# A change to a kernel

A Trainium2 kernel in raw Bass. Each change is traced through the code before it is run; then its result is given, and at the end why.

## The inputs

From the reference program:

~~~python
kernel_name = 'mk_gnn_resnorm_d1_gnn_r32_6c48cc'
~~~

The reference program's inputs, by name, type and shape:

~~~text
x: float32 [3125, 128]
src: int32 [100000]
dst: int32 [100000]
L0_gnn_Wq: float32 [2, 128, 128]
L0_gnn_bq: float32 [2, 128]
L0_gnn_Wk: float32 [2, 128, 128]
L0_gnn_bk: float32 [2, 128]
L0_gnn_Wv: float32 [2, 128, 128]
L0_gnn_bv: float32 [2, 128]
L0_gnn_Wo: float32 [2, 128, 128]
L0_gnn_bo: float32 [2, 128]
L0_gnn_Wpos: float32 [2, 128, 128]
L0_gnn_bpos: float32 [2, 128]
L0_gnn_Wdeg: float32 [2, 1, 128]
L0_gnn_bdeg: float32 [2, 128]
L0_gnn_ln1_g: float32 [2, 128]
L0_gnn_ln1_b: float32 [2, 128]
L0_gnn_ln2_g: float32 [2, 128]
L0_gnn_ln2_b: float32 [2, 128]
L0_gnn_W1: float32 [2, 128, 512]
L0_gnn_b1: float32 [2, 512]
L0_gnn_W2: float32 [2, 512, 128]
L0_gnn_b2: float32 [2, 128]
~~~

## The kernel

This version passes the check below. Parts that the changes do not touch are left out, as marked.

~~~python
import math
import numpy as np
import concourse.bass as bass
from concourse import mybir
from contextlib import ExitStack
F32 = mybir.dt.float32
BF16 = mybir.dt.bfloat16
I32 = mybir.dt.int32
ALU = mybir.AluOpType
ACT = mybir.ActivationFunctionType
AX = mybir.AxisListType
N, E, D, H, L, FF = 3125, 100000, 128, 8, 2, 512
HD = D // H
P = 128
NT = -(-N // P)
NLAST = N - (NT - 1) * P
GC = 8
GE = GC * P
WHOLE = E // GE
SECOND = GE // 2
FIRST = E - WHOLE * GE - SECOND
NG = WHOLE + 2
MW = D + H
SLOTS = 4
ROWS = 3
TURN = 2 * ROWS
UN = 5
TURN_OF_DVE = 4
NU = NT // UN
FC = FF // P
LO = 64
HI = -(-N // (2 * LO)) * 2
ER = E // P
EREST = E - P * ER
HB = 28
NHB = -(-E // (P * HB))
EC = NHB * HB
HOTS = 3
ROWS_AT = 3
FOLD_AT = 5
STATS_AT = 3
SCALES_AT = 5
QKV_AT = 9
ZT_BY = NHB - 3
EARLY_KV = 8
EARLY_AT = NHB - EARLY_KV
TAB_PIECES = (0, 6, 12, 18, 22, NT)
FIRST_SLOT, SLOT_END = 18, 42
NSLOT = SLOT_END - FIRST_SLOT
TAIL = 1
PAD = 16
EPS = 1e-5
CLIP = 50.0
SCALE = float(HD) ** 0.5
MEAN_DEG = (E + N) / N
TOFF = 32
FAR = 1 << 20
MAXPAIRS = NG * NT
WORD_BITS = 12
WORD = 1 << WORD_BITS
assert MAXPAIRS + TOFF < WORD and MAXPAIRS * WORD < 1 << 24
assert 2 * SLOT_END % TURN == 0 and 2 * SLOT_END + 10 < NG and 2 * FIRST_SLOT % TURN_OF_DVE == 0 and 2 * SLOT_END % TURN_OF_DVE == 0 and 2 * PAD >= NSLOT and NT % UN == 0 and 0 < FIRST <= SECOND and HB % 2 == 0 and ER < EC and NG % SLOTS == 3
def gnn_program(nc, x_d, src_d, dst_d, W, out_d):
    ctx = ExitStack()
    with ctx:
        def sb(name, shape, dt=F32):
            return ctx.enter_context(nc.sbuf_tensor(name, shape, dt))
        def sem(name):
            return ctx.enter_context(nc.semaphore(name))
        def spread(ap, axis, n):
            new = ap.unsqueeze(axis)
            shape = list(new.shape)
            shape[axis] = n
            return new.broadcast_to(shape)
        def sems(name, n=L):
            return [sem(f"{name}{i}") for i in range(n)]
        x = sb("x", [P, NT, D])
        qkv = sb("qkv", [P, NT, 3 * D])
# ... lines 79 to 87 left out
        hotT = sb("hotT", [P, 2, GE], BF16)
# ... lines 89 to 144 left out
        def row_buf(k, dt=F32):
            return kv_flat[0:NG, k * GE:(k + 1) * GE].bitcast(dt) if dt != F32 else kv_flat[0:NG, k * GE:(k + 1) * GE]
# ... lines 147 to 157 left out
        def carve(at, *shape):
            names = " ".join(f"d{k}" for k in range(len(shape)))
            sizes = {f"d{k}": n for k, n in enumerate(shape)}
            return qf[:, at:at + math.prod(shape)].rearrange(f"p ({names}) -> p {names}", **sizes)
        hot_lo = [carve(i * LO * HB, HB, LO) for i in range(HOTS)]
        hot_hi = [carve(HOTS * LO * HB + i * HI * HB, HB, HI) for i in range(HOTS)]
        lo_ref = sb("lo_ref", [P, LO // 2, 2], BF16)[:, :, :]
        count_bufs = [kv_flat[:, 3 * GE + i * EC:3 * GE + (i + 1) * EC] for i in range(3)]
        lo_i, hi_i = (buf.bitcast(I32) for buf in count_bufs[0:2])
        src_lo = count_bufs[2].bitcast(BF16).rearrange("p (c two) -> p c two", two=2)
        src_hi = hotT[:, :, :].rearrange("p b e -> p (b e)")[:, 0:2 * EC].rearrange("p (c two) -> p c two", two=2)
        src_ci = prod[:, 0:EC].bitcast(I32)
        zT_all = acc[:, :, 0:D]
        self_dots, self_ok, self_clip, self_scores = (
            msg[:, 0, :, :].rearrange("p c n -> p (c n)")[:, k * NT * H:(k + 1) * NT * H] for k in range(4))
        hid_slot = sb("hid_slot", [P, FF])
        ag, agT, x2, x3, z1T, z2, z2T = ([one[:, :]] for one in one_of_each.values())
        z1 = [z[:, 0, :]]
        x2_of = [x2[0], x2_odd[:, :]]
        hid = [hid_slot[:, :]]
        ps = ctx.enter_context(nc.psum_tensor("ps", [P, 8, 512], F32))
        qd = ps[:, 0:2, :].rearrange("p b n -> p (b n)")
        agg = ps[:, 2, 0:MW]
        lanes = ps[:, 3, 0:P]
        shares = ps[:, 7, 0:GC * H].rearrange("p (c h) -> p c h", h=H)
        cnt = ps[:, 4, 0:2 * HI]
        tp_first = [ps[:, u, 0:P] for u in range(2)]
        kv_banks = (2, 3, 5, 6, 0, 1)
        kv_first = ([ps[:, kv_banks[t // 2], t % 2 * 2 * D:(t % 2 + 1) * 2 * D] for t in range(EARLY_KV)] +
                    [ps[:, kv_banks[(t - EARLY_KV + 4) % 6], 0:2 * D] for t in range(EARLY_KV, NT)])
        def bank(b, n):
            return ps[:, b, 0:n]
        in_slot = {"agT": bank(5, P), "o": bank(5, P), "z1T": bank(5, P), "h": [ps[:, 6, c * P:(c + 1) * P] for c in range(FC)],
                   "y": bank(6, P), "z2T": bank(4, P), "qkv": bank(4, 3 * D)}
        in_tail = {"agT": bank(7, P), "o": bank(1, P), "z1T": bank(7, P), "h": [bank(2 + c, P) for c in range(FC)],
                   "y": bank(0, P), "z2T": bank(7, P), "kv": bank(3, 2 * D), "q": bank(6, D)}
        q_first = [ps[:, t // 4 % 4, t % 4 * D:(t % 4 + 1) * D] for t in range(NT)]
        kv_tab = [nc.dram_tensor(f"kv_tab{l}", [NT * P, 2 * D], F32) for l in range(L)]
        out_tab = nc.dram_tensor("out_tab", [NT * P, D], F32)
        pad_clear = sem("pad_clear")
        rows_clear = sem("rows_clear")
        refs_done = sem("refs_done")
        consts = sem("consts")
        src_in = sem("src_in")
        edges_in = sem("edges_in")
        x_clear = sem("x_clear")
        x_in = sem("x_in")
        raw_in = sems("raw_in")
        kept_in = sems("kept_in")
        chain = sem("chain")
        src_rows = sem("src_rows")
        rows_T = sem("rows_T")
        cols_read = sem("cols_read")
        hot_ready = sem("hot_ready")
        hot_used = sem("hot_used")
# ... lines 213 to 251 left out
        prod_done = sems("prod_done")
# ... lines 253 to 255 left out
        exp_done = sems("exp_done")
# ... lines 257 to 264 left out
        agT_ps = sems("agT_ps")
# ... lines 266 to 296 left out
        NCONST = 14
        RAW_LOADS = 16
        KEPT_LOADS = 4
        def pair_words(eng, base):
            read = {}
            def word(d):
                if d not in read:
                    w = eng.value_load(pair_tab[0:1, bass.ds(base + d + 2, 1)], min_val=0, max_val=MAXPAIRS * WORD + WORD - 1)
                    least = 0 if isinstance(base, int) and base + d < 0 else 1
                    read[d] = (eng.snap((w >> WORD_BITS).with_bounds(min_val=least, max_val=MAXPAIRS)),
                               eng.snap((w & (WORD - 1)).with_bounds(min_val=1, max_val=MAXPAIRS + TOFF)))
                return read[d]
            return word
        def tile_of(eng, pr, shift):
            return eng.snap((pr + TOFF - shift).with_bounds(min_val=0, max_val=NT - 1))
        def after(eng, semaphore, n):
            if not isinstance(n, int) or n > 0:
                eng.wait_ge(semaphore, n)
        def chunks_of(g):
            return -(-edges_of(g)[1] // P) if isinstance(g, int) else GC
        def edges_of(g):
            row = NG - 1 - g
            return ((0, FIRST), (FIRST, SECOND))[row] if row < 2 else (FIRST + SECOND + (row - 2) * GE, GE)
        def runs(slot, back):
            return slot is not None and (not isinstance(slot, int) or 0 <= slot - back < NSLOT)
        def slot_at(g):
            return g // 2 - FIRST_SLOT
        def slot_tile(eng, j):
            t = eng.value_load(slot_tab[0:1, bass.ds(j, 1)], min_val=0, max_val=NT - 1)
            return eng.snap(t.with_bounds(min_val=0, max_val=NT - 1))
        def tail_start(eng):
            t = eng.value_load(slot_tab[0:1, NSLOT:NSLOT + 1], min_val=0, max_val=NT - TAIL)
            return eng.snap(t.with_bounds(min_val=0, max_val=NT - TAIL))
        def settle(eng):
            eng.wait_ge(consts, NCONST)
        def wait_for_number(eng, semaphore, n):
            eng.wait_ge(semaphore, n)
            eng.sem_inc(numbers_read, 1)
        def slots_less_tiles(eng):
            return eng.value_load(slot_tab[0:1, NSLOT + 1:NSLOT + 2], min_val=NSLOT - NT + TAIL, max_val=NSLOT)
        def early_number(eng, done):
            return eng.snap(done + slots_less_tiles(eng))
        def early_tile(eng, done):
            return eng.snap((NT - 1 - done).with_bounds(min_val=0, max_val=NT - 1))
        def tail_number(eng):
            return eng.snap(slots_less_tiles(eng) + (NT - TAIL))
        def at(t):
            return bass.ds(t, 1)
        def transposed_by(k):
            return 0 if k <= QKV_AT else min(NT, -(-NT * (k - QKV_AT) // (ZT_BY - QKV_AT)))
# ... lines 347 to 360 left out
                def load(to, what, done=raw_in):
                    sp.dma_start(to, what).then_inc(done[l], 16)
# ... lines 363 to 383 left out
                def store(t, s):
                    if l < L - 1:
                        to = kv_tab[l + 1][t * P:(t + 1) * P, :] if isinstance(t, int) else kv_tab[l + 1][bass.ds(t * P, P), :]
                        sp.dma_start(to, qkv[:, at(t), D:3 * D].rearrange("p o d -> p (o d)")).then_inc(row_out[l], 16)
                    else:
                        to = out_d[t * P:(t + 1) * P, :] if isinstance(t, int) else out_tab[bass.ds(t * P, P), :]
                        sp.dma_start(to, z2[s]).then_inc(row_out[l], 16)
                def stored(n):
                    if not isinstance(n, int) or n > 0:
                        wait_for_number(sp, row_out[l], 16 * n)
                def ready(n):
                    wait_for_number(sp, next_done if l < L - 1 else z2_done[l], n)
# ... lines 396 to 426 left out
        def _(pool):
# ... lines 428 to 454 left out
            for l in range(L):
# ... lines 456 to 461 left out
                for g in range(NG):
# ... lines 463 to 467 left out
                    for c in range(chunks_of(g)):
                        pool.indirect_dma_start(kv[:, u, c, :], None, kv_tab[l][:, :],
                                                bass.IndirectOffsetOnAxis(ap=src_idx[:, c, at(g)], axis=0)).then_inc(kv_in[l][u], 16)
        @block.scalar
        def _(act):
            links = [0]
            def link(ins):
                links[0] += 1
                ins.then_inc(act_chain, 1)
                act.wait_ge(act_chain, links[0])
            def stats_sd():
                act.wait_ge(mv_done, 3)
                nc.scalar.activation(sd[:, :], var[:, :], ACT.Sqrt, bias=eps_col[:, :]).then_inc(sd_done, 1)
            def normalise(t):
                after(act, tp_done, t - UN + 1)
                nc.scalar.activation(z[:, t % UN, :], x[:, t, :], ACT.Identity,
                                     bias=nmr[:, at(t)], scale=rstd[:, at(t)]).then_inc(z_done, 1)
# ... lines 485 to 497 left out
            def fold_cols(l):
                act.wait_ge(f_ps, 3 * l + 1)
                nc.scalar.activation(posT, ps[:, 5, 0:P], ACT.Copy).then_inc(f_act, 1)
                link(nc.scalar.activation(cvec[:, 0:1], ps[:, 5, P:P + 1], ACT.Identity, bias=vecs[:, l, 4:5]))
                link(nc.scalar.activation(cvec[:, 1:2], cvec[:, 0:1], ACT.Identity, bias=vecs[:, l, 5:6]))
                nc.scalar.activation(c_bc, shared[:, :], ACT.Copy, scale=cvec[:, 1:2])
                nc.scalar.activation(wd_bc, ones[:, :], ACT.Copy, scale=vecs[:, l, 6:7]).then_inc(f_act, 1)
            def fold_scaled(l):
                act.wait_ge(f_ps, 3 * l + 2)
                nc.scalar.activation(w_scaled, ps[:, 6, 0:3 * D], ACT.Copy, scale=vecs[:, l, 0:1]).then_inc(f_act, 1)
            def fold_kept(l):
                act.wait_ge(f_ps, 3 * l + 3)
                nc.scalar.activation(wfold[:, l, :], ps[:, 7, 0:3 * D], ACT.Copy)
                nc.scalar.activation(degw[:, l, :], ps[:, 5, 0:3 * D], ACT.Copy)
                nc.scalar.activation(b1f[:, l, :], ps[:, 6, 0:FC], ACT.Copy)
                nc.scalar.activation(w1g[:, l, :], w1, ACT.Copy, scale=vecs[:, l, 2:3]).then_inc(f_done, 1)
# ... lines 514 to 526 left out
            for l in range(L):
                def copy_agT(n, s, banks):
                    act.wait_ge(agT_ps[l], n + 1)
                    nc.scalar.activation(agT[s], banks["agT"], ACT.Copy).then_inc(agT_done[l], 1)
                def inverse_root(n, s, which, moments, log, scale):
                    act.wait_ge(moments, n + 1)
                    nc.scalar.activation(spot[:, s, which, 8:9], spot[:, s, which, 7:8], ACT.Ln, bias=eps_col[:, :]).then_inc(log, 1)
                    act.wait_ge(log, n + 1)
                    nc.scalar.activation(spot[:, s, which, 9:10], spot[:, s, which, 8:9], ACT.Exp, scale=-0.5).then_inc(scale, 1)
                def scale_x2(n, s):
                    inverse_root(n, s, 0, x2_moments[l], x2_log[l], x2_scale[l])
                def scale_x3(n, s):
                    inverse_root(n, s, 1, x3_moments[l], x3_log[l], x3_scale[l])
                def copy_z1T(n, s, banks):
                    act.wait_ge(z1T_ps[l], n + 1)
                    nc.scalar.activation(z1T[s], banks["z1T"], ACT.Copy).then_inc(z1T_done[l], 1)
                def gelu(n, s, banks):
                    act.wait_ge(h_ps[l], n + 1)
                    for c in range(FC):
                        last = nc.scalar.activation(hid[s][:, c * P:(c + 1) * P], banks["h"][c], ACT.Gelu, bias=b1f[:, l, c:c + 1])
                    last.then_inc(h_done[l], 1)
                def copy_z2T(n, s, banks):
                    if l < L - 1:
                        act.wait_ge(z2T_ps, n + 1)
                        nc.scalar.activation(z2T[s], banks["z2T"], ACT.Identity, bias=1.0).then_inc(z2T_done, 1)
                def gelu_only():
                    nc.scalar.preload_act_table_set("gelu_and_others")
                def log_and_exp():
                    nc.scalar.preload_act_table_set("natural_log_exp_and_others")
# ... lines 556 to 558 left out
                for i in range(NU):
                    tb = slice(UN * i, UN * i + UN)
                    if l == 0:
                        act.wait_ge(qkv_done, UN * i + UN)
                    nc.scalar.activation(q_parts[:, tb, 0:D], qkv[:, tb, 0:D], ACT.Copy).then_inc(q_part[0], 1)
                for i in range(NU):
                    tb = slice(UN * i, UN * i + UN)
# ... lines 566 to 573 left out
                def one_hots(word, d, r, n):
                    a = word(d - 1)[0]
                    b, shift = word(d)
                    act.wait_ge(rows_in[l][r], 16 * (n + 1))
                    with act.Fori(a, b) as pr:
                        t = tile_of(act, pr, shift)
                        act.wait_ge(hotT_ready[l], pr + 1)
                        nc.scalar.activation(dist[:, :], dst_rows[:, r, :], ACT.Abs, bias=neg_node[:, at(t)]).then_inc(dist_done[l], 1)
                        act.wait_ge(dist_done[l], pr + 1)
                        act.wait_ge(hotT_used[l], pr + 1)
                        nc.scalar.activation(hotT[:, bass.ds(pr % 2, 1), :], dist[:, :], ACT.Relu, bias=1.0, scale=-1.0).then_inc(hotT_ready[l], 1)
                def weights(u, g):
                    act.wait_ge(att_done[l], g + 1)
                    nch = chunks_of(g)
                    scores = att[:, 0:nch * H].rearrange("p (c h) -> p c h", h=H)
                    nc.scalar.activation(msg[:, u % 2, 0:nch, D:MW], scores, ACT.Exp, scale=1.0 / SCALE)
                    nc.scalar.activation(shares[:, 0:nch, :], scores, ACT.Exp, scale=1.0 / SCALE).then_inc(exp_done[l], 1)
                act.wait_ge(self_att, l + 1)
                nc.scalar.activation(acc[:, :, D:MW], self_scores.rearrange("p (t h) -> p t h", h=H), ACT.Exp,
                                     scale=1.0 / SCALE).then_inc(self_exp, 1)
                word = pair_words(act, 0)
                one_hots(word, 0, 0, 0)
                if l == 0:
                    fold_kept(1)
                one_hots(word, 1, 1, 0)
                def edge_group(word, d, g, u, r, n, slot=None):
                    even, odd = (slot is not None and u % 2 == k for k in (0, 1))
                    if even and runs(slot, 1):
                        copy_z1T(slot - 1, 0, in_slot)
                    if even and runs(slot, 2):
                        scale_x3(slot - 2, 0)
                    weights(u, g)
                    if odd and runs(slot, 0):
                        scale_x2(slot, 0)
                    if even and runs(slot, 1):
                        gelu_only()
                        gelu(slot - 1, 0, in_slot)
                    if even and runs(slot, 2):
                        copy_z2T(slot - 2, 0, in_slot)
                    if even and runs(slot, 0):
                        copy_agT(slot, 0, in_slot)
                    if even and runs(slot, 1):
                        log_and_exp()
                    if not isinstance(g, int) or g + 2 < NG:
                        one_hots(word, d + 2, r, n)
                for g in range(TURN):
                    edge_group(word, g, g, g, (g + 2) % ROWS, (g + 2) // ROWS)
                with act.Fori(1, 2 * FIRST_SLOT // TURN) as i:
                    word = pair_words(act, TURN * i)
                    for u in range(TURN):
                        edge_group(word, u, TURN * i + u, u, (u + 2) % ROWS, TURN // ROWS * i + (u + 2) // ROWS)
                word = pair_words(act, 0)
                for g in range(2 * FIRST_SLOT, 2 * FIRST_SLOT + TURN):
                    edge_group(word, g, g, g, (g + 2) % ROWS, (g + 2) // ROWS, slot=slot_at(g))
                with act.Fori(2 * FIRST_SLOT // TURN + 1, 2 * SLOT_END // TURN) as i:
                    word = pair_words(act, TURN * i)
                    number = act.snap((TURN // 2 * i - FIRST_SLOT).with_bounds(min_val=TURN // 2, max_val=NSLOT - TURN // 2))
                    for u in range(TURN):
                        edge_group(word, u, TURN * i + u, u, (u + 2) % ROWS, TURN // ROWS * i + (u + 2) // ROWS, slot=number + u // 2)
                word = pair_words(act, 0)
# ... lines 634 to 658 left out
        def _(dve):
            links = [0]
            def link(ins):
                links[0] += 1
                ins.then_inc(chain, 1)
                dve.wait_ge(chain, links[0])
            def tile_stats(t):
                nc.vector.bn_stats(stats[:, at(t), :], x[:, at(t), :]).then_inc(st_done, 1)
            def variance():
                dve.wait_ge(st_done, NT)
                nc.vector.tensor_tensor(half_gap[:, :], stats[:, :, 1], stats[:, :, 4], ALU.subtract)
                nc.vector.tensor_tensor(mean2[:, :], stats[:, :, 1], stats[:, :, 4], ALU.add)
                nc.vector.tensor_tensor(sq_dev[:, :], stats[:, :, 2], stats[:, :, 5], ALU.add).then_inc(mv_done, 1)
                dve.wait_ge(mv_done, 1)
                nc.vector.scalar_tensor_tensor(out=gap2[:, :], in0=half_gap[:, :], scalar=0.25, in1=half_gap[:, :],
                                               op0=ALU.mult, op1=ALU.mult).then_inc(mv_done, 1)
                dve.wait_ge(mv_done, 2)
                nc.vector.scalar_tensor_tensor(out=var[:, :], in0=sq_dev[:, :], scalar=1.0 / D, in1=gap2[:, :],
                                               op0=ALU.mult, op1=ALU.add).then_inc(mv_done, 1)
            def scales():
                dve.wait_ge(sd_done, 1)
                nc.vector.reciprocal(rstd[:, :], sd[:, :]).then_inc(rstd_done, 1)
                dve.wait_ge(rstd_done, 1)
                link(nc.vector.scalar_tensor_tensor(out=nmr[:, :], in0=mean2[:, :], scalar=-0.5, in1=rstd[:, :],
                                                    op0=ALU.mult, op1=ALU.mult))
                nc.vector.tensor_scalar(nmr[:, :], nmr[:, :], 1.0, None, ALU.add).then_inc(nmr_done, 1)
# ... lines 685 to 696 left out
            def hot_block(k):
                dve.wait_ge(hot_used, k + 1)
                for hots, parts, n in ((hot_lo, src_lo, LO), (hot_hi, src_hi, HI)):
                    last = nc.vector.tensor_tensor(hots[k % HOTS].rearrange("p c (n two) -> p c n two", two=2),
                                                   spread(lo_ref[:, 0:n // 2, :], 1, HB),
                                                   spread(parts[:, k * HB:(k + 1) * HB, :], 2, n // 2), ALU.is_equal)
                last.then_inc(hot_ready, 1)
            def tile_counts():
                dve.wait_ge(src_rows, 2)
                nc.vector.tensor_reduce(ext[:, 0:1], dst_f, AX.X, ALU.min).then_inc(ext_ready, 1)
                dve.wait_ge(dst_away, 1)
                link(nc.vector.tensor_reduce(ext[:, 1:2], dst_back, AX.X, ALU.min))
                dve.wait_ge(ext_ready, 1)
                link(nc.vector.tensor_scalar(ext[:, 1:2], ext[:, 1:2], -1.0, float(N - 1), ALU.mult, ALU.add))
                link(nc.vector.tensor_copy(ext_i[:, :], ext[:, :]))
                link(nc.vector.tensor_single_scalar(ext_t[:, :], ext_i[:, :], 7, ALU.arith_shift_right))
                link(nc.vector.tensor_copy(tiles[:, :], ext_t[:, :]))
                nc.vector.scalar_tensor_tensor(out=npair[:, :], in0=tiles[:, 1:2], scalar=1.0, in1=tiles[:, 0:1],
                                               op0=ALU.add, op1=ALU.subtract).then_inc(npair_ready, 1)
# ... lines 716 to 741 left out
            def pair_words_out():
                dve.wait_ge(pair_ps, 1)
                first_ps, count_ps, tile_ps = (ps[0:1, 7, 128 * k:128 * k + NG] for k in (1, 2, 3))
                link(nc.vector.memset(pair_f[:, 2, :], float(TOFF)))
                link(nc.vector.tensor_copy(pair_f[:, 0, 2:], first_ps))
                link(nc.vector.tensor_tensor(pair_f[:, 1, 2:], pair_f[:, 0, 2:], count_ps, ALU.add))
                link(nc.vector.scalar_tensor_tensor(out=pair_f[:, 0, 2:], in0=pair_f[:, 0, 2:], scalar=float(TOFF), in1=tile_ps,
                                                    op0=ALU.add, op1=ALU.subtract))
                link(nc.vector.scalar_tensor_tensor(out=pair_f[:, 2, 2:], in0=pair_f[:, 1, 2:], scalar=float(WORD), in1=pair_f[:, 0, 2:],
                                                    op0=ALU.mult, op1=ALU.add))
                link(nc.vector.tensor_copy(pair_tab[:, :], pair_f[:, 2, :]))
                slot_words_out()
# ... lines 754 to 778 left out
            for t in range(NT):
                dve.wait_ge(qkv_ps, t + 1)
                nc.vector.scalar_tensor_tensor(out=qkv[:, t, D:3 * D], in0=degw[:, 0, D:3 * D], scalar=degn[:, t:t + 1],
                                               in1=kv_first[t], op0=ALU.mult, op1=ALU.add).then_inc(kv_done, 1)
            tile_counts()
            for t in range(NT):
                dve.wait_ge(q_ps, t // 4 + 1)
                nc.vector.scalar_tensor_tensor(out=qkv[:, t, 0:D], in0=degw[:, 0, 0:D], scalar=degn[:, t:t + 1],
                                               in1=q_first[t], op0=ALU.mult, op1=ALU.add).then_inc(qkv_done, 1)
                if t == UN:
                    pair_words_out()
            dve.wait_ge(tab_ready, 1)
            for l in range(L):
                def blocks():
                    return dve.Fori(0, NU)
                def rest(tb):
                    return acc[:, tb, 0:D]
                with blocks() as i:
# ... lines 797 to 800 left out
                    nc.vector.tensor_tensor(prod[:, 0:UN * D].rearrange("p (t d) -> p t d", d=D), qkv[:, tb, 0:D],
                                            qkv[:, tb, D:2 * D], ALU.mult).then_inc(self_prod, 1)
                    dve.wait_ge(q_part[0], l * NU + i + 1)
                    nc.vector.tensor_tensor(rest(tb), qkv[:, tb, 0:D], q_parts[:, tb, 0:D], ALU.subtract).then_inc(q_rest, 1)
                    dve.wait_ge(self_prod, l * NU + i + 1)
                    nc.vector.tensor_reduce(self_dots[:, bass.ds(UN * H * i, UN * H)],
# ... lines 807 to 810 left out
                dve.wait_ge(self_mask, l + 1)
                nc.vector.tensor_tensor(self_scores, self_clip, self_ok, ALU.mult).then_inc(self_att, 1)
                with blocks() as i:
                    tb = bass.ds(UN * i, UN)
# ... lines 815 to 818 left out
                with blocks() as i:
                    tb = bass.ds(UN * i, UN)
                    nc.vector.tensor_tensor(acc[:, tb, 0:D].rearrange("p t (h d) -> p t h d", d=HD),
                                            qkv[:, tb, 2 * D:3 * D].rearrange("p t (h d) -> p t h d", d=HD),
                                            spread(acc[:, tb, D:MW], 3, HD), ALU.mult).then_inc(self_msg, 1)
                dve.wait_ge(self_msg, l * NU + NU)
                dve.wait_ge(f_done, L)
                link(nc.vector.tensor_copy(lanes, lane_row[:, :]))
                dve.sem_inc(evac_done[l], 2)
                def evacuate(end, shift):
                    t = tile_of(dve, end - 1, shift)
                    dve.wait_ge(agg_done[l], end)
                    dve.wait_ge(evac_done[l], end + 1)
                    nc.vector.tensor_tensor(acc[:, at(t), :], acc[:, at(t), :],
                                            agg.unsqueeze(1), ALU.add).then_inc(evac_done[l], 1)
                def one_hot(u, g, t, done):
                    nch = chunks_of(g)
                    nc.vector.scalar_tensor_tensor(out=hot[:, u % 2, 0:nch, :], in0=dst_col[:, 0:nch, at(g)].broadcast_to([P, nch, P]),
                                                   scalar=neg_base[:, at(t)], in1=spread(lanes, 1, nch),
                                                   op0=ALU.add, op1=ALU.is_equal).then_inc(done[l], 1)
                def further_tiles(u, g, a, b, shift):
                    with dve.If(b > a + 1):
                        with dve.Fori(a + 1, b) as pr:
                            dve.wait_ge(agg_done[l], pr)
                            one_hot(u, g, tile_of(dve, pr, shift), hot_more)
                            evacuate(pr, shift)
                x_in_l = x if l == 0 else x1
                def share_out(t, n, s):
                    nc.vector.reciprocal(rsum[:, s, :], acc[:, at(t), D:MW].rearrange("p o h -> p (o h)")).then_inc(rs_done[l], 1)
                    dve.wait_ge(rs_done[l], n + 1)
                    nc.vector.tensor_tensor(ag[s].rearrange("p (h d) -> p h d", d=HD),
                                            acc[:, at(t), 0:D].rearrange("p o (h d) -> p (o h) d", d=HD),
                                            spread(rsum[:, s, :], 2, HD), ALU.mult).then_inc(ag_done[l], 1)
                def moments(n, s, which, source, summed, stats_done, moments_done):
                    settle(dve)
                    dve.wait_ge(summed, n + 1)
                    nc.vector.bn_stats(spot[:, s, which, 0:6], source).then_inc(stats_done, 1)
                    settle(dve)
                    dve.wait_ge(stats_done, n + 1)
                    nc.vector.bn_aggr(spot[:, s, which, 6:8], spot[:, s, which, 0:6]).then_inc(moments_done, 1)
                def add_attention(t, n, s, banks, x2s):
                    dve.wait_ge(o_ps[l], n + 1)
                    nc.vector.tensor_tensor(x2s.unsqueeze(1), x_in_l[:, at(t), :], banks["o"].unsqueeze(1), ALU.add).then_inc(x2_sum[l], 1)
                    moments(n, s, 0, x2s, x2_sum[l], x2_stats[l], x2_moments[l])
                def normalise_x2(n, s, x2s):
                    dve.wait_ge(x2_scale[l], n + 1)
                    nc.vector.tensor_scalar(z1[s], x2s, spot[:, s, 0, 6:7], spot[:, s, 0, 9:10],
                                            ALU.subtract, ALU.mult).then_inc(z1_done[l], 1)
                def add_ffn(t, n, s, banks, x2s):
                    dve.wait_ge(y_ps[l], n + 1)
                    if l < L - 1:
                        nc.vector.tensor_tensor(x1[:, at(t), :], x2s.unsqueeze(1), banks["y"].unsqueeze(1), ALU.add).then_inc(x3_sum[l], 1)
                        moments(n, s, 1, x1[:, at(t), :].rearrange("p o d -> p (o d)"), x3_sum[l], x3_stats[l], x3_moments[l])
                    else:
                        nc.vector.tensor_tensor(x3[s], x2s, banks["y"], ALU.add).then_inc(x3_sum[l], 1)
                        dve.wait_ge(x3_sum[l], n + 1)
                        nc.vector.tensor_tensor(x3[s].unsqueeze(1), x3[s].unsqueeze(1), x[:, at(t), :], ALU.add).then_inc(x3_first, 1)
                        moments(n, s, 1, x3[s], x3_first, x3_stats[l], x3_moments[l])
                def normalise_x3(t, n, s, before=None):
                    dve.wait_ge(x3_scale[l], n + 1)
                    if l < L - 1:
                        source = x1[:, at(t), :]
                    else:
                        source = x3[s].unsqueeze(1)
                        before = n if before is None else before
                        if not isinstance(before, int) or before > 0:
                            dve.wait_ge(row_out[l], 16 * before)
                    nc.vector.tensor_scalar(z2[s].unsqueeze(1), source, spot[:, s, 1, 6:7], spot[:, s, 1, 9:10],
                                            ALU.subtract, ALU.mult).then_inc(z2_done[l], 1)
                def next_row(t, n, s, banks, before=None):
                    if l < L - 1:
                        dve.wait_ge(next_ps, n + 1)
                        before = n if before is None else before
                        if not isinstance(before, int) or before > 0:
                            dve.wait_ge(row_out[l], 16 * before)
                        nc.vector.scalar_tensor_tensor(out=qkv[:, at(t), :], in0=degw[:, l + 1, :].unsqueeze(1), scalar=degn[:, at(t)],
                                                       in1=banks["qkv"].unsqueeze(1), op0=ALU.mult, op1=ALU.add).then_inc(next_done, 1)
                def edge_group(u, i, g, word, d, ahead=True, slot=None):
                    half = msg[:, u % 2, :, :]
                    b, shift = word(d)
                    even, odd = (slot is not None and u % 2 == k for k in (0, 1))
                    nch = chunks_of(g)
                    full, scores = nch * P, nch * H
                    a, last_shift = word(d - 1)
                    one_hot(u, g, tile_of(dve, a, shift), hot_done)
                    dve.wait_ge(kv_in[l][u], 16 * (GC * i + nch))
                    dve.wait_ge(hotT_used[l], b + 2)
                    nc.vector.tensor_tensor(prod[:, 0:full].rearrange("p (c d) -> p c d", d=D), kv[:, u, 0:nch, 0:D],
                                            qd[:, 0:full].rearrange("p (c d) -> p c d", d=D), ALU.mult).then_inc(prod_done[l], 1)
                    if runs(slot, 0):
                        current = slot_tile(dve, slot)
                    if odd and runs(slot, 1):
                        passed = slot_tile(dve, slot - 1)
                    if runs(slot, 2):
                        finished = slot_tile(dve, slot - 2)
                    this, other = (x2_of[(u // 2 + k) % 2] for k in (0, 1))
                    dve.wait_ge(prod_done[l], g + 1)
                    nc.vector.tensor_reduce(dots[:, 0:scores], prod[:, 0:full].rearrange("p (n d) -> p n d", d=HD), AX.X, ALU.add).then_inc(dot_done[l], 1)
                    dve.wait_ge(dot_done[l], g + 1)
                    nc.vector.tensor_tensor(not_nan[:, 0:scores], dots[:, 0:scores], dots[:, 0:scores], ALU.is_equal).then_inc(hot_more[l], 1)
                    nc.vector.tensor_scalar(clipped[:, 0:scores], dots[:, 0:scores], CLIP * SCALE, -CLIP * SCALE, ALU.min, ALU.max).then_inc(mask_done[l], 1)
                    dve.wait_ge(mask_done[l], g + 1)
                    nc.vector.tensor_tensor(att[:, 0:scores], clipped[:, 0:scores], not_nan[:, 0:scores], ALU.mult).then_inc(att_done[l], 1)
                    if even and runs(slot, 2):
                        normalise_x3(finished, slot - 2, 0)
                    if odd and runs(slot, 0):
                        add_attention(current, slot, 0, in_slot, this)
                    if odd and runs(slot, 2):
                        next_row(finished, slot - 2, 0, in_slot)
                    opened = isinstance(g, int) and g == 0
                    if not opened:
                        further_tiles(u + 1, g - 1, word(d - 2)[0], a, last_shift)
                    if even and runs(slot, 0):
                        dve.wait_ge(evac_done[l], a + 1)
                        share_out(current, slot, 0)
                    if ahead:
                        word(d + 1)
                    dve.wait_ge(exp_done[l], g + 1)
                    nc.vector.tensor_tensor(half[:, 0:nch, 0:D].rearrange("p c (h d) -> p c h d", d=HD),
                                            kv[:, u, 0:nch, D:2 * D].rearrange("p c (h d) -> p c h d", d=HD),
                                            spread(shares[:, 0:nch, :], 3, HD), ALU.mult).then_inc(msg_done[l], 1)
                    if even and runs(slot, 0):
                        dve.wait_ge(ag_done[l], slot + 1)
                    if not opened:
                        evacuate(a, last_shift)
                    if odd and runs(slot, 1):
                        add_ffn(passed, slot - 1, 0, in_slot, other)
                    if odd and runs(slot, 0):
                        normalise_x2(slot, 0, this)
                word = pair_words(dve, 0)
                for g in range(SLOTS):
                    edge_group(g, 0, g, word, g)
                with dve.Fori(1, 2 * FIRST_SLOT // SLOTS) as i:
                    word = pair_words(dve, SLOTS * i)
                    for u in range(SLOTS):
                        edge_group(u, i, SLOTS * i + u, word, u, ahead=u < SLOTS - 1)
                word = pair_words(dve, 0)
                for g in range(2 * FIRST_SLOT, 2 * FIRST_SLOT + TURN_OF_DVE):
                    edge_group(g % SLOTS, g // SLOTS, g, word, g, slot=slot_at(g))
# ... lines 958 to 996 left out
                if l < L - 1:
                    for ready, banked, done, a, b in ((1, in_tail["kv"], next_done, D, 3 * D),
# ... lines 999 to 1002 left out
                        nc.vector.scalar_tensor_tensor(out=qkv[:, 0, a:b], in0=degw[:, l + 1, a:b], scalar=degn[:, 0:1],
                                                       in1=banked, op0=ALU.mult, op1=ALU.add).then_inc(done, 1)
                if l < L - 1:
                    dve.wait_ge(next_done, n + TAIL)
# ... lines 1007 to 1009 left out
        def _(pe):
            MM = nc.tensor.matmul
# ... lines 1012 to 1014 left out
            def count(k):
                pe.wait_ge(hot_ready, k + 1)
                for c in range(0, HB, 2):
                    last = MM(cnt, hot_lo[k % HOTS][:, c:c + 2, :], hot_hi[k % HOTS][:, c:c + 2, :], start=False, stop=True, skip_group_check=True)
                last.then_inc(hot_used, 1)
            def row_transposes():
                pe.wait_ge(src_rows, 2)
                pe.wait_ge(consts, NCONST)
                for which, bank in ((src_f, 0), (dst_f, 2)):
                    for c in range(GC):
                        last = MM(ps[:, bank + c // 4, (c % 4) * NG:(c % 4 + 1) * NG], which[:, c * P:(c + 1) * P], mirror[:, :], start=True, stop=True)
                    last.then_inc(rows_T, 1)
            def pair_sums():
                pe.wait_ge(consts, NCONST)
                pe.wait_ge(npair_ready, 1)
                MM(ps[0:1, 7, 128:128 + NG], npair[:, :], opened_before[:, :], start=True, stop=True)
                MM(ps[0:1, 7, 256:256 + NG], npair[:, :], mirror[:, :], start=True, stop=True)
                MM(ps[0:1, 7, 384:384 + NG], tiles[:, 0:1], mirror[:, :], start=True, stop=True)
                MM(ps[0:1, 7, 0:NG], tiles[:, 1:2], mirror[:, :], start=True, stop=True).then_inc(pair_ps, 1)
            def fold_transpose(l):
                pe.wait_ge(raw_in[l], 16 * RAW_LOADS)
                pe.wait_ge(consts, NCONST)
                after(pe, f_done, l)
                for out, what in ((ps[:, 5, 0:P], ident[:, :]), (ps[:, 5, P:P + 1], vecs[:, l, 1:2])):
                    MM(out, wpos, what, start=True, stop=False)
                    last = MM(out, ident[:, :], what, start=False, stop=True)
                last.then_inc(f_ps, 1)
            def fold_weights(l):
                pe.wait_ge(f_act, 3 * l + 1)
                MM(ps[:, 6, 0:3 * D], posT, wqkv, start=True, stop=True).then_inc(f_ps, 1)
            def fold_centre(l):
                pe.wait_ge(f_act, 3 * l + 2)
                pe.wait_ge(f_act, 3 * l + 3)
                MM(ps[:, 7, 0:3 * D], centre[:, :], w_scaled, start=True, stop=False)
                MM(ps[:, 7, 0:3 * D], c_bc, wqkv, start=False, stop=False)
            def fold_degree(l):
                MM(ps[:, 7, 0:3 * D], shared[0:1, :], bqkv_row, start=False, stop=True)
                MM(ps[:, 5, 0:3 * D], wd_bc, wqkv, start=True, stop=True)
            def fold_hidden(l):
                for c in range(FC):
                    MM(ps[:, 6, c:c + 1], w1[:, c * P:(c + 1) * P], vecs[:, l, 3:4], start=True, stop=False)
                    last = MM(ps[:, 6, c:c + 1], b1_row[:, c * P:(c + 1) * P], ones[0:1, 0:1], start=False, stop=True)
                last.then_inc(f_ps, 1)
            def first_transpose(t):
                pe.wait_ge(cols_read, 2)
                pe.wait_ge(z_done, t + 1)
                after(pe, zT_done, t - 1)
                nc.tensor.transpose(tp_first[t % 2], z[:, t % UN, :], ident[:, :]).then_inc(tp_done, 1)
            def project_kv(t):
                pe.wait_ge(zT_done, t + 1)
                MM(kv_first[t], zT_all[:, t, :], wfold[:, 0, D:3 * D], start=True, stop=True).then_inc(qkv_ps, 1)
# ... lines 1066 to 1086 left out
            for t in range(NT):
# ... lines 1088 to 1092 left out
                if t % 4 == 3 or t == NT - 1:
                    last.then_inc(q_ps, 1)
            pe.wait_ge(qkv_done, NT)
            for part in (fold_transpose, fold_weights, fold_centre, fold_degree, fold_hidden):
                part(1)
            for l in range(L):
                pe.wait_ge(kept_in[l], 16 * KEPT_LOADS)
                def spare_products(n, b):
                    for _ in range(n):
                        MM(bank(b, 3 * D), zeros[:, :], q_parts[:, 0, :], start=True, stop=True)
                def transpose_ag(n, s, banks):
                    pe.wait_ge(ag_done[l], n + 1)
                    nc.tensor.transpose(banks["agT"], ag[s], ident[:, :]).then_inc(agT_ps[l], 1)
                def project_out(n, s, banks):
                    pe.wait_ge(agT_done[l], n + 1)
                    MM(banks["o"], agT[s], wo[:, l, :], start=True, stop=False)
                    MM(banks["o"], ones[0:1, :], bo_row[:, l, :], start=False, stop=True).then_inc(o_ps[l], 1)
                def transpose_z1(n, s, banks):
                    pe.wait_ge(z1_done[l], n + 1)
                    nc.tensor.transpose(banks["z1T"], z1[s], ident[:, :]).then_inc(z1T_ps[l], 1)
                def hidden(n, s, banks):
                    pe.wait_ge(z1T_done[l], n + 1)
                    for c in range(FC):
                        last = MM(banks["h"][c], w1g[:, l, c * P:(c + 1) * P], z1T[s], start=True, stop=True)
                    last.then_inc(h_ps[l], 1)
                def project_ffn(n, s, banks):
                    pe.wait_ge(h_done[l], n + 1)
                    for c in range(FC):
                        MM(banks["y"], hid[s][:, c * P:(c + 1) * P], w2[:, l, c, :], start=(c == 0), stop=False)
                    MM(banks["y"], ones[0:1, :], b2_row[:, l, :], start=False, stop=True).then_inc(y_ps[l], 1)
                def transpose_z2(n, s, banks):
                    if l < L - 1:
                        pe.wait_ge(z2_done[l], n + 1)
                        nc.tensor.transpose(banks["z2T"], z2[s], ident[:, :]).then_inc(z2T_ps, 1)
                def project_next(n, s, banks):
                    if l < L - 1:
                        pe.wait_ge(z2T_done, n + 1)
                        MM(banks["qkv"], z2T[s], wfold[:, l + 1, :], start=True, stop=True).then_inc(next_ps, 1)
                def gather_q(u, g, a, b, shift):
                    if not (isinstance(g, int) and g == 0):
                        pe.wait_ge(prod_done[l], g)
                    def gather_pair(pr, first):
                        t = tile_of(pe, pr, shift)
                        pe.wait_ge(hotT_ready[l], pr + 2)
                        for c in range(chunks_of(g)):
                            for k in range(3):
                                last = MM(qd[:, c * P:(c + 1) * P], hotT[:, bass.ds(pr % 2, 1), c * P:(c + 1) * P],
                                          q_parts[:, at(t), k * D:(k + 1) * D], start=first and c % 4 == 0 and k == 0,
                                          stop=True, skip_group_check=True)
                        last.then_inc(hotT_used[l], 1)
                    gather_pair(a, True)
                    with pe.If(b > a + 1):
                        with pe.Fori(a + 1, b) as pr:
                            gather_pair(pr, False)
                def sum_pair(u, g, pr, first=False):
                    if first:
                        pe.wait_ge(hot_done[l], g + 1)
                    else:
                        pe.wait_ge(hot_more[l], pr + (1 if isinstance(g, int) and g == NG - 1 else 2))
                    pe.wait_ge(evac_done[l], pr + 2)
                    nch = chunks_of(g)
                    for c in range(nch):
                        last = MM(agg, hot[:, u % 2, c, :], msg[:, u % 2, c, :], start=(c == 0), stop=(c == nch - 1))
                        if first and c == 0:
                            last.then_inc(sum_begun[l], 1)
                    last.then_inc(agg_done[l], 1)
                def sum_further(u, g, a, b):
                    with pe.If(b > a + 1):
                        with pe.Fori(a + 1, b) as pr:
                            sum_pair(u, g, pr)
                def tail_biases():
                    pe.wait_ge(prod_done[l], NG)
                    MM(in_tail["o"], ones[0:1, :], bo_row[:, l, :], start=True, stop=False)
                    MM(in_tail["y"], ones[0:1, :], b2_row[:, l, :], start=True, stop=False)
# ... lines 1167 to 1237 left out
                for c in range(FC):
                    pe.wait_ge(hid_part[l], c + 1)
                    last = MM(in_tail["y"], hid[0][:, c * P:(c + 1) * P], w2[:, l, c, :], start=False, stop=(c == FC - 1))
                last.then_inc(y_ps[l], 1)
                if l < L - 1:
                    spare_products(6, 4)
                transpose_z2(n, 0, in_tail)
                if l < L - 1:
                    pe.wait_ge(z2T_done, n + 1)
                    MM(in_tail["kv"], z2T[0], wfold[:, l + 1, D:3 * D], start=True, stop=True).then_inc(tail_ps, 1)
                    MM(in_tail["q"], z2T[0], wfold[:, l + 1, 0:D], start=True, stop=True).then_inc(tail_ps, 1)
_WEIGHTS = ["Wq", "bq", "Wk", "bk", "Wv", "bv", "Wo", "bo", "Wpos", "bpos", "Wdeg", "bdeg",
            "ln1_g", "ln1_b", "ln2_g", "ln2_b", "W1", "b1", "W2", "b2"]
def kernel(**inputs):
# ... lines 1252 to 1257 left out
    def given(name):
        a = _np.ascontiguousarray(inputs[name])
        arrays[f"in_{name}"] = a
        return nc.dram_tensor(f"in_{name}", a.shape, _mybir.dt.from_np(a.dtype), kind="ExternalInput").ap()
    x, src, dst = given("x"), given("src"), given("dst")
    weights = {k: given(f"L0_gnn_{k}") for k in _WEIGHTS}
    out = nc.dram_tensor("out_0", (N, D), _mybir.dt.float32, kind="ExternalOutput").ap()
# ... lines 1265 to 1268 left out
~~~

## The check

Each version is built for the chip and then run in the instruction-level simulator with its race detector on. The run must end, and the outputs must be finite and agree with the reference within bounds. A version can fail by a data race, a semaphore race, a deadlock, NaN or inf, wrong values, a read of memory that it has not written, or a refusal by the build. The simulator fills memory that was never written with NaN and refuses most reads of bytes that still belong to an earlier tile.

## Change 1, to the kernel above

~~~diff
--- before.py
+++ after.py
@@ -176,9 +176,9 @@
         x2_of = [x2[0], x2_odd[:, :]]
         hid = [hid_slot[:, :]]
         ps = ctx.enter_context(nc.psum_tensor("ps", [P, 8, 512], F32))
-        qd = ps[:, 0:2, :].rearrange("p b n -> p (b n)")
+        qd = [ps[:, b:b + 2, :].rearrange("p b n -> p (b n)") for b in (0, 3)]
         agg = ps[:, 2, 0:MW]
-        lanes = ps[:, 3, 0:P]
+        lanes = ps[:, 7, P:2 * P]
         shares = ps[:, 7, 0:GC * H].rearrange("p (c h) -> p c h", h=H)
         cnt = ps[:, 4, 0:2 * HI]
         tp_first = [ps[:, u, 0:P] for u in range(2)]
@@ -188,7 +188,7 @@
         def bank(b, n):
             return ps[:, b, 0:n]
         in_slot = {"agT": bank(5, P), "o": bank(5, P), "z1T": bank(5, P), "h": [ps[:, 6, c * P:(c + 1) * P] for c in range(FC)],
-                   "y": bank(6, P), "z2T": bank(4, P), "qkv": bank(4, 3 * D)}
+                   "y": bank(6, P), "z2T": ps[:, 5, P:2 * P], "qkv": ps[:, 6, P:P + 3 * D]}
         in_tail = {"agT": bank(7, P), "o": bank(1, P), "z1T": bank(7, P), "h": [bank(2 + c, P) for c in range(FC)],
                    "y": bank(0, P), "z2T": bank(7, P), "kv": bank(3, 2 * D), "q": bank(6, D)}
         q_first = [ps[:, t // 4 % 4, t % 4 * D:(t % 4 + 1) * D] for t in range(NT)]
@@ -609,6 +609,8 @@
                         gelu_only()
                         gelu(slot - 1, 0, in_slot)
                     if even and runs(slot, 2):
+                        if l < L - 1 and runs(slot, 0):
+                            act.wait_ge(agT_ps[l], slot + 1)
                         copy_z2T(slot - 2, 0, in_slot)
                     if even and runs(slot, 0):
                         copy_agT(slot, 0, in_slot)
@@ -904,7 +906,7 @@
                     dve.wait_ge(kv_in[l][u], 16 * (GC * i + nch))
                     dve.wait_ge(hotT_used[l], b + 2)
                     nc.vector.tensor_tensor(prod[:, 0:full].rearrange("p (c d) -> p c d", d=D), kv[:, u, 0:nch, 0:D],
-                                            qd[:, 0:full].rearrange("p (c d) -> p c d", d=D), ALU.mult).then_inc(prod_done[l], 1)
+                                            qd[u % 2][:, 0:full].rearrange("p (c d) -> p c d", d=D), ALU.mult).then_inc(prod_done[l], 1)
                     if runs(slot, 0):
                         current = slot_tile(dve, slot)
                     if odd and runs(slot, 1):
@@ -1129,14 +1131,14 @@
                         pe.wait_ge(z2T_done, n + 1)
                         MM(banks["qkv"], z2T[s], wfold[:, l + 1, :], start=True, stop=True).then_inc(next_ps, 1)
                 def gather_q(u, g, a, b, shift):
-                    if not (isinstance(g, int) and g == 0):
-                        pe.wait_ge(prod_done[l], g)
+                    if not (isinstance(g, int) and g < 2):
+                        pe.wait_ge(prod_done[l], g - 1)
                     def gather_pair(pr, first):
                         t = tile_of(pe, pr, shift)
                         pe.wait_ge(hotT_ready[l], pr + 2)
                         for c in range(chunks_of(g)):
                             for k in range(3):
-                                last = MM(qd[:, c * P:(c + 1) * P], hotT[:, bass.ds(pr % 2, 1), c * P:(c + 1) * P],
+                                last = MM(qd[u % 2][:, c * P:(c + 1) * P], hotT[:, bass.ds(pr % 2, 1), c * P:(c + 1) * P],
                                           q_parts[:, at(t), k * D:(k + 1) * D], start=first and c % 4 == 0 and k == 0,
                                           stop=True, skip_group_check=True)
                         last.then_inc(hotT_used[l], 1)
~~~

### Trace

1. The hunks, in order.
- `qd` becomes two PSUM buffers of 1024 fp32 columns: banks 0-1 and banks 3-4.
- `lanes` moves from bank 3 to bank 7, columns 128:256, beside `shares` (bank 7, columns 0:64).
- `in_slot["z2T"]` moves from bank 4 to bank 5, columns 128:256. `in_slot["qkv"]` moves from bank 4 to bank 6, columns 128:512.
- ScalarE gains `act.wait_ge(agT_ps[l], slot + 1)` before `copy_z2T`.
- VectorE's product reads `qd[u % 2]`.
- `gather_q` waits for `prod_done >= g - 1` from g = 2 on and writes `qd[u % 2]`.

2. Legality and space. All slices lie inside `ps` of shape [128, 8, 512]. `ps[:, 6, 128:512]` holds 384 fp32 columns in one bank. Each gather output is 128 columns, and `c % 4 == 0` opens each of the two banks in both buffers. `one_hot` takes `lanes` as its only PSUM tensor input. No SBUF is added.

3. The relaxed wait on `qd`. WHOLE = 97, NG = 99, FIRST = 160, so group 0 has 2 chunks, group 1 has 4 and the rest have 8.
- g = 0 writes bank 0 and g = 1 writes bank 3, with no wait on `prod_done`.
- g = 2 waits for `prod_done >= 1`, the product of group 0, which was the last reader of `qd[0]`.
- g = 50 waits for 49, the product of group 48. g = 98 waits for 97, the product of group 96.
- The read side waits for `hotT_used >= b + 2`, which the last gather matmul of the group raises.

The reuse at distance two is closed by `pe.wait_ge(prod_done[l], g - 1)`. The parity of `u` on VectorE equals that of g, since SLOTS = 4 is even. The calls of `gather_q` are left out.

4. Earlier users of banks 3-4. Is the unguarded gather of g = 1 in bank 3 ordered after the earlier readers? In layer 0, `q_first` and `kv_first` use bank 3, and `pe.wait_ge(qkv_done, NT)` precedes the layer loop. For layer 1, the tail of layer 0 reads `in_tail["kv"]` in bank 3 at lines 998-1004. The TensorE waits at the start of a layer are left out, so this place is not decided.

5. `lanes` in bank 7: who writes it and when. VectorE writes it once per layer after `dve.wait_ge(f_done, L)`, which follows `fold_kept(1)` reading `ps[:, 7, 0:3 * D]`. The write is therefore after the fold's use of bank 7, and the `link` orders it before the first `one_hot`. The tail's bank-7 writes of `agT`, `z1T` and `z2T` cover columns 0:128 only, so the values of `lanes` stay intact.

6. Bank 7 during the edge loop. Its accesses now include these two, on different engines.
- ScalarE, in `weights`: `act.wait_ge(att_done[l], g + 1)`, then `activation(msg...)`, then `activation(shares[:, 0:nch, :], ...).then_inc(exp_done[l], 1)`, a write of bank 7 on all 128 partitions.
- VectorE, in `one_hot`: `in1=spread(lanes, 1, nch)`, a read of bank 7 on all 128 partitions.

The Trainium skill, PSUM — Partial Sum Buffer, states that two different engines on one bank and quadrant at once collide, and that this holds for disjoint columns as well. So every read of `lanes` has to be ordered against every write of `shares`.

7. The `one_hot` at the head of `edge_group`. For group g + 1 it follows `dve.wait_ge(exp_done[l], g + 1)` of group g, so it comes after the write of `shares` for g. The write for g + 1 waits for `att_done >= g + 2`, raised by a VectorE instruction issued after further semaphore waits in that group. The same page gives VectorE's queue as strict FIFO. This read sits between the two writes.

8. The `one_hot` inside `further_tiles`. The VectorE order in group g is:
- `tensor_tensor(att...).then_inc(att_done[l], 1)`
- `further_tiles(u + 1, g - 1, word(d - 2)[0], a, last_shift)`
- `dve.wait_ge(exp_done[l], g + 1)`

Is the read in the middle ordered against ScalarE's write of `shares` for g? The increment of `att_done` releases ScalarE. VectorE then waits only for `agg_done >= pr`. For the first trip, pr = a + 1 of group g - 1, that count comes from TensorE's first `sum_pair` of group g - 1. Its printed waits are `hot_done >= g` and `evac_done`, and neither depends on `exp_done` of group g. In the other direction, ScalarE waits only on `att_done`, which is raised before this read. The wait on `exp_done` comes after the read. No printed line orders the pair either way. With `lanes` in bank 3 the two accesses were in different banks; now they share bank 7.

9. Does the branch run? It needs `b > a + 1`, a group whose destinations span more than one tile. There are 25 tiles and 99 groups. With destinations sorted, a tile holds on average about 4096 edges, so on average about every fourth group of 1024 edges straddles a boundary, up to 24 times per layer. With unsorted destinations every group spans many tiles. Either way the unordered pair appears early in layer 0, well before the slots begin at g = 36. The two accesses also start together, directly after the `att_done` increment.

10. Bank 5 in the slots. `z2T` now shares it with `agT`, `o` and `z1T`. At an even group, `copy_z1T(slot - 1)` comes first on ScalarE, and the new wait puts `copy_z2T` after TensorE's `agT` transpose for the slot. Can that wait deadlock? `copy_agT` waits for the same count `slot + 1` on the next lines, so a cycle needs the `agT` transpose to depend on `z2T_done` of slot - 2. That is decided in pe_group, which is left out.

11. Bank 6 in the slots. `qkv` overlaps `h[1..3]`. `project_next(slot - 2)` waits for `z2T_done`, raised after `gelu(slot - 1)` in ScalarE's FIFO, so `h` has been read. `project_ffn(slot - 1)` writes `y` in bank 6 in the same period in which `next_row` reads `qkv` there, and the printed wait `next_ps` covers that write only if TensorE issues `project_ffn` before `project_next`. TensorE's order would decide it, and those lines are left out. This arises no earlier than slot 2, at g = 40.

12. Weighing. The fault met first is the pair from step 8: VectorE's read of `lanes` in `further_tiles` against ScalarE's write of `shares`, both in bank 7. It is unordered on every schedule once a group spans two tiles, and it rests on printed lines only. The bank-5 and bank-6 questions of steps 10 and 11 come later and are of the same kind. The bytes are disjoint, so a pass remains possible if the detector overlooks the bank, but the forecast is a PSUM bank conflict.

Verdict before the run: it fails with a data race (chance of passing: 14 in 100).

### Result

The version failed with a data race.

~~~text
PsumBankConflict: PSUM bank conflict (core 0): DVE READ(ps) and the earlier Activation WRITE(ps) both use PSUM bank 7, partitions 0-31, and nothing orders them: the earlier instruction is Activation instruction #104 and engine DVE is only synchronized with Activation instructions through #98.
Prior Instruction I-7059 : ACT Activation out=[dt.float32@ps_set+3584:[[4096, 128], [1, 64]]] in=[dt.float32@att_set:[[64, 128], [1, 64]], 0, 0.25, 0] func=ActivationFunctionType.Exp  update:S[exp_done0]++1
Current Instruction I-12099 : DVE TensorScalarPtr out=[dt.float32@hot_set:[[2048, 128], [1, 1024]]] in=[dt.float32@dst_col_set:[[792, 128], [99, 8], [0, 128]], dt.float32@neg_base_set:R[DVE_tmp_12106][[25, 128], [1, 1]], dt.float32@ps_set+3712:[[4096, 128], [0, 8], [1, 128]]] op0=AluOpType.add reverse0=False op1=AluOpType.is_equal reverse1=False apply_transpose=False is_tensor_scalar_addr=False is_scalar_tensor_tensor=True is_tensor_tensor_scan=False negate_second_output=False  update:S[hot_more0]++1
~~~

## Trying a fix

Step 8 found it: ScalarE instruction #104 writes `shares` (`ps` offset 3584, bank 7) as `exp_done0` rises, while `further_tiles` reads `lanes` (offset 3712, same bank); VectorE is synchronized only through #98. Every `one_hot` must leave bank 7, so `lanes` names its SBUF source `lane_row`.

~~~diff
--- before.py
+++ after.py
@@ -179,5 +179,5 @@
         qd = [ps[:, b:b + 2, :].rearrange("p b n -> p (b n)") for b in (0, 3)]
         agg = ps[:, 2, 0:MW]
-        lanes = ps[:, 7, P:2 * P]
+        lanes = lane_row[:, :]
         shares = ps[:, 7, 0:GC * H].rearrange("p (c h) -> p c h", h=H)
         cnt = ps[:, 4, 0:2 * HI]
@@ -826,5 +826,4 @@
                 dve.wait_ge(self_msg, l * NU + NU)
                 dve.wait_ge(f_done, L)
-                link(nc.vector.tensor_copy(lanes, lane_row[:, :]))
                 dve.sem_inc(evac_done[l], 2)
                 def evacuate(end, shift):
~~~

`one_hot` then reads no PSUM, so bank 7 keeps only `shares` in the edge loop, and no wait is added that could close a cycle. `lane_row` is still read at the start of layer 1, so it likely stays intact; its allocation and later aliases are not printed. The second SBUF tensor input likely starts at partition 0 as well. The larger risk is a hidden conflict in bank 5 or 6, from steps 10 and 11. Chance of passing: 60 in 100.

The patched version passed the check.

The run confirms that `one_hot` can take `lane_row` from SBUF in both layers; the patched version was not run on a chip. The patch cures the conflict and keeps both `qd` buffers, but gives up `lanes` in PSUM. "Every `one_hot` must leave bank 7" is too strong: only the read in `further_tiles` was unordered, as steps 7 and 8 show. That `lane_row` stays intact was guessed from left-out lines.

## Why change 1 failed

The rule that decides the case comes from the Trainium skill, PSUM — Partial Sum Buffer: two engines on one bank and quadrant at once collide, even at disjoint columns. Before the change `lanes` lay in bank 3 and `shares` in bank 7, so the missing order did no harm. On a chip an overlap would raise the collision error and can give the reader wrong data, and so corrupt `hot`.

The trace in hindsight. Step 8 decided it. Step 3 is false in "FIRST = 160, so group 0 has 2 chunks, group 1 has 4 and the rest have 8": `edges_of` uses `row = NG - 1 - g`, so group 98 has 2 chunks, group 97 has 4, and groups 0 to 96 have 8.

Its "g = 0 writes bank 0 and g = 1 writes bank 3" falls with it: with 8 chunks each they write banks 0-1 and 3-4. Step 4 should therefore also have asked about bank 4, which the tail's `h` and `spare_products(6, 4)` use.

Step 9's "start together" is loose: ScalarE runs the Exp into `msg` before the one into `shares`, and VectorE first waits for `agg_done`.

Steps 4, 10 and 11 rested on left-out lines. The patched version leaves the change's use of banks 3 to 6 and the new ScalarE wait alone, and it passed, so the simulator found no race or deadlock there. No run tested any of those hunks alone.

To carry over. When a change moves a PSUM tensor into a bank that another engine already uses, list every access to that bank, including those inside conditional blocks such as `further_tiles`, and check that semaphores, together with queue order, order each pair from different engines that touches the same quadrant of the bank, reads against reads included. Disjoint columns do not separate them; different quadrants do.
